# A change to a kernel

A Trainium2 kernel in Tile. Each change is traced through the code before it is run; then its result is given, and at the end why.

## The inputs

From the reference program:

~~~python
kernel_name = 'mk_macaron_d2_jaxref_r4_6c9dce'
~~~

The reference program's inputs, by name, type and shape:

~~~text
L0_attn_x: float32 [2, 2048, 256]
L0_attn_W_in: float32 [256, 512]
L0_attn_conv_w: float32 [256, 1, 3]
L0_attn_W_B: float32 [256, 16]
L0_attn_W_C: float32 [256, 16]
L0_attn_W_delta: float32 [256, 256]
L0_attn_delta_base: float32 [256]
L0_attn_W_tau: float32 [256, 256]
L0_attn_A_log: float32 [256, 16]
L0_attn_W_out: float32 [256, 256]
L0_ffn_w_gate: float32 [704, 256]
L0_ffn_w_up: float32 [704, 256]
L0_ffn_w_down: float32 [256, 704]
L1_attn_W_qkv: float32 [256, 3072]
L1_attn_W_o1: float32 [1024, 256]
L1_attn_W_o2: float32 [256, 256]
L1_attn_gamma: float32 [256]
L1_ffn_Wg: float32 [256, 16]
L1_ffn_bg: float32 [16]
L1_ffn_W1: float32 [16, 256, 1024]
L1_ffn_b1: float32 [16, 1024]
L1_ffn_W2: float32 [16, 1024, 256]
L1_ffn_b2: float32 [16, 256]
~~~

## The kernel

This version passes the check below. Parts that the changes do not touch are left out, as marked.

~~~python
from contextlib import ExitStack
import concourse.bass as bass
import concourse.tile as tile
from concourse import mybir
from concourse._compat import with_exitstack
# ... lines 6 to 15 stand in the diff
KD = D // P
W = 512
NG = B * L // W
GT = W // P
TPB = L // P
GPB = L // W
FF = 704
FFH = FF // 2
NFF = (FF + P - 1) // P
FPB = 16
FPW = KD * FF
NS = 16
NE, CAP, HID = 16, 256, 1024
NH = HID // P
HEADS, HD = 16, 64
INNER = HEADS * HD
# ... lines 32 to 34 left out
class Block:
    def __init__(self, ctx, tc, a):
        self.ctx, self.tc, self.nc, self.a = ctx, tc, tc.nc, a
        nc = self.nc
        cp = ctx.enter_context(tc.tile_pool(name="const", bufs=1))
        self.cp = cp
        self.small = ctx.enter_context(tc.tile_pool(name="small", bufs=4))
        self.ident = cp.tile([P, P], F32, name="ident")
        nc.gpsimd.memset(self.ident, 1.0)
        nc.gpsimd.affine_select(
            out=self.ident, in_=self.ident, compare_op=ALU.is_equal, fill=0.0,
            base=0, pattern=[[-1, P]], channel_multiplier=1,
# ... lines 47 to 56 stand in the diff
        for j, s in enumerate(srcs):
            st = self.small.tile([P, 6], F32, name="bst")
            nc.vector.bn_stats(st, s)
            nc.vector.bn_aggr(mv[:, j, :], st)
        ve = self.small.tile([P, n], F32, name="ve")
        nc.vector.tensor_scalar(ve, mv[:, :, 1], EPS, None, ALU.add)
        rs = self.small.tile([P, n], F32, name="rs")
        nc.gpsimd.tensor_tensor(rs, ve, self.nhalf[:, :n], ALU.pow)
        return mv, rs
    def ln_apply(self, dst, src, st, j):
        mv, rs = st
        self.nc.vector.tensor_scalar(
            dst, src, mv[:, j, 0:1], rs[:, j : j + 1], ALU.subtract, ALU.mult
        )
    def transpose(self, out, in_):
        n = in_.shape[0]
        self.nc.tensor.transpose(out, in_, self.ident[:n, :n])
    def mm(self, out, pairs):
        for i, (lhsT, rhs) in enumerate(pairs):
            self.nc.tensor.matmul(out, lhsT, rhs, start=i == 0, stop=i == len(pairs) - 1)
    def fp4(self, pool, src, n):
# ... lines 78 to 83 left out
        def new(name):
            return pool.tile([P, f], F32, name=f"{name}{f}")[:n]
        scale = self.small.tile([P, FPW // FPB], F32, name="fscale")
        amax = self.small.tile([P, FPW // FPB], F32, name="famax")
        sc, am, stt = scale[:n, :nb], amax[:n, :nb], nc.vector.scalar_tensor_tensor
        nc.vector.tensor_reduce(am, blocks(src), axis=AX.X, op=ALU.max, apply_absolute_value=True)
# ... lines 90 to 94 left out
        rec = self.small.tile([P, FPW // FPB], F32, name="frec")
        nc.vector.reciprocal(rec[:n, :nb], scale[:n, :nb])
        half = self.small.tile([P, FPW // FPB], F32, name="fhalf")
# ... lines 98 to 101 left out
        hi, lo = new("fhi"), new("flo")
# ... lines 103 to 117 left out
    def ffn_weights(self, wp):
# ... lines 119 to 122 left out
        with self.tc.tile_pool(name="fw", bufs=1) as sp, self.tc.tile_pool(
            name="fwp", bufs=4, space=PSUM
        ) as pp:
            whole = FF // P
            for name, dst in (("L0_ffn_w_gate", self.wgT), ("L0_ffn_w_up", self.wuT)):
                for r0, m, n in ((0, whole, P), (whole * P, 1, FF - whole * P)):
                    raw = sp.tile([P, whole, D], F32, name="fwraw")[:n, :m, :]
# ... lines 130 to 133 left out
                    for r in range(m):
                        ps = pp.tile([P, KD, P], F32, name="fwt")
                        for k in range(KD):
                            at = r * D + k * P
                            self.transpose(ps[:, k, :n], q[:, at : at + P])
                        at = r0 + r * P
                        nc.scalar.copy(dst[:, :, at : at + n], ps[:, :, :n])
            raw = sp.tile([P, KD, FF], F32, name="fwraw2")
# ... lines 142 to 145 left out
            for c in range(NFF):
                n = min(P, FF - c * P)
                ps = pp.tile([P, KD, P], F32, name="fwt")
                for r in range(KD):
                    at = r * FF + c * P
                    self.transpose(ps[:n, r, :], q[:, at : at + n])
                nc.scalar.copy(self.wdT[:n, c, :], ps[:n].rearrange("p r d -> p (r d)"))
    def ffn(self):
        nc = self.nc
        with self.tc.tile_pool(name="ff", bufs=3) as sp, self.tc.tile_pool(
# ... lines 156 to 166 stand in the diff
                for k in range(KD):
                    self.transpose(ps[:, k, :], xq[:, k * P : (k + 1) * P])
                xT = sp.tile([P, KD, P], F32, name="fxT")
                nc.scalar.copy(xT, ps[:, :KD, :])
                h = sp.tile([P, FF], F32, name="fh")
                for hf in range(2):
                    cols = slice(hf * FFH, (hf + 1) * FFH)
                    pg = pp.tile([P, FFH], F32, name="fpg")
# ... lines 175 to 181 left out
            def second(i, h):
                hq = self.fp4(sp, h, P)
                hT = sp.tile([P, NFF, P], F32, name="fhT")
                for c0 in range(0, NFF, GT):
                    ps = pp.tile([P, GT, P], F32, name="ftr")
                    for c in range(c0, min(NFF, c0 + GT)):
                        n = min(P, FF - c * P)
                        self.transpose(ps[:n, c - c0, :], hq[:, c * P : c * P + n])
                        if n < P:
                            nc.scalar.copy(hT[:n, c, :], ps[:n, c - c0, :])
                    whole = min(FF // P, c0 + GT)
                    nc.scalar.copy(hT[:, c0:whole, :], ps[:, : whole - c0, :])
# ... lines 194 to 202 stand in the diff
                for j in range(GT):
                    held.append(first(g * GT + j, xq[:, j * D : (j + 1) * D]))
                    if len(held) > 2:
                        second(*held.pop(0))
                xq = ahead
            for h in held:
                second(*h)
    def mamba(self):
        nc, a, tc = self.nc, self.a, self.tc
        with ExitStack() as cx:
            wp = cx.enter_context(tc.tile_pool(name="mw", bufs=1))
            bp = cx.enter_context(tc.tile_pool(name="mb", bufs=1))
            sp = cx.enter_context(tc.tile_pool(name="ms", bufs=2))
            pp = cx.enter_context(tc.tile_pool(name="mp", bufs=2, space=PSUM))
            py = cx.enter_context(tc.tile_pool(name="mpy", bufs=1, space=PSUM))
            def rows(name, n):
                t = wp.tile([P, KD, n], F32, name=f"m{name}")
                src = a[f"L0_attn_{name}"]
# ... lines 221 to 243 left out
            nc.vector.tensor_scalar(ah, am, 0.5, None, ALU.mult)
            tiny = wp.tile([P, 1], F32, name="mtiny")
            nc.vector.memset(tiny, 1e-6)
            sel = wp.tile([2 * NS, 2 * NS, P], F32, name="msel")
            nc.gpsimd.memset(sel, 1.0)
            nc.gpsimd.affine_select(
                out=sel, in_=sel, compare_op=ALU.is_equal, fill=0.0,
                base=0, pattern=[[-1, 2 * NS], [0, P]], channel_multiplier=1,
# ... lines 252 to 268 stand in the diff
                            ps,
                            [(w_in[:, k, m * P : (m + 1) * P], xT[:, k, :]) for k in range(KD)],
                        )
                        if m < KD:
                            nc.scalar.copy(raw[:, m, 1 + g * W : 1 + (g + 1) * W], ps)
                        else:
                            nc.scalar.activation(
                                gate[:, m - KD, g * W : (g + 1) * W], ps, AF.Silu
                            )
            def convolve(raw, val):
                for g in range(GPB):
                    for k in range(KD):
                        c = sp.tile([P, W], F32, name="mcv")
                        at = [raw[:, k, g * W + o : g * W + o + W] for o in range(3)]
# ... lines 283 to 319 left out
            def scan(b, g, bc, delta, dv, gate, carry):
                cols = slice(g * W, (g + 1) * W)
                ys = [py.tile([P, W], F32, name=f"my{k}") for k in range(KD)]
                for s in range(NS):
# ... lines 324 to 329 left out
                    for k in range(KD):
# ... lines 331 to 343 left out
                        nc.gpsimd.tensor_tensor(th, th, bs, ALU.mult)
                        nc.vector.tensor_tensor_scan(
                            h, ea, th, carry[:, k, one] if g else 0.0, ALU.mult, ALU.add
                        )
                        nc.gpsimd.tensor_copy(carry[:, k, one], h[:, W - 1 : W])
                        nc.vector.tensor_tensor(hc, h, pc, ALU.mult)
                        nc.tensor.matmul(ys[k], self.ident, hc, start=s == 0, stop=s == NS - 1)
                yg = sp.tile([P, KD, W], F32, name="myg", bufs=1)
# ... lines 352 to 363 stand in the diff
                val = bp.tile([P, KD, L], F32, name="mval")
                carry = bp.tile([P, KD, NS], F32, name="mcarry")
                nc.gpsimd.memset(raw[:, :, 0:1], 0.0)
                nc.gpsimd.memset(raw[:, :, L + 1 : L + 2], 0.0)
                project(b, raw, gate)
                convolve(raw, val)
                ahead = steps(0, val)
# ... lines 371 to 377 stand in the diff
            wp = cx.enter_context(tc.tile_pool(name="ew", bufs=1))
            sp = cx.enter_context(tc.tile_pool(name="es", bufs=3))
            pp = cx.enter_context(tc.tile_pool(name="ep", bufs=2, space=PSUM))
            pl = cx.enter_context(tc.tile_pool(name="epl", bufs=1, space=PSUM))
            def load(e):
                w1 = sp.tile([P, KD, HID], F32, name="ew1")
                nc.sync.dma_start(out=w1, in_=a["L1_ffn_W1"][e].rearrange("(k p) h -> p k h", p=P))
                w2 = sp.tile([P, NH, D], F32, name="ew2")
                nc.sync.dma_start(out=w2, in_=a["L1_ffn_W2"][e].rearrange("(k p) d -> p k d", p=P))
                b2 = sp.tile([P, D], F32, name="eb2")
                nc.sync.dma_start(out=b2, in_=a["L1_ffn_b2"][e].partition_broadcast(P))
                return w1, w2, b2
# ... lines 390 to 409 left out
            slots = iota("eslots", CAP, 0, 1, 0)
# ... lines 411 to 413 left out
            before = wp.tile([P, P], F32, name="ebefore")
            nc.gpsimd.memset(before, 1.0)
            nc.gpsimd.affine_select(
                out=before, in_=before, compare_op=ALU.is_gt, fill=0.0,
                base=0, pattern=[[1, P]], channel_multiplier=-1,
            )
            ones = wp.tile([P, P], F32, name="eones")
# ... lines 421 to 431 stand in the diff
                        self.transpose(ps[:, k, :], xn[:, k * P : (k + 1) * P])
                    xT = sp.tile([P, KD, P], F32, name="exT")
                    nc.scalar.copy(xT, ps)
                    self.mm(plog[:, i, :], [(xT[:, k, :], wg[:, k, :]) for k in range(KD)])
            def by_tile(t):
                return t.unsqueeze(2).to_broadcast([P, NT, NE])
            def by_expert(t):
                return t.unsqueeze(1).to_broadcast([P, NT, NE])
            def new(name, n=NE):
                return wp.tile([P, NT, n] if n else [P, NT], F32, name=name)
# ... lines 442 to 450 left out
            gate = new("egate", 0)
# ... lines 452 to 455 left out
            flat = one.rearrange("p t e -> p (t e)")
# ... lines 457 to 491 left out
            for e in range(NE):
# ... lines 493 to 495 left out
                xT = sp.tile([P, KD, CAP], F32, name="exeT")
# ... lines 497 to 514 left out
                for c in range(CAP // P):
                    ps = pp.tile([P, D], F32, name="epy")
                    self.mm(
                        ps, [(hT[:, h, c * P : (c + 1) * P], w2[:, h, :]) for h in range(NH)]
                    )
                    y = sp.tile([P, D], F32, name="ey")
                    nc.vector.tensor_tensor(y, ps, b2, ALU.add)
# ... lines 522 to 767 stand in the diff
        aps[name] = nc.dram_tensor(
            f"in_{name}", v.shape, mybir.dt.from_np(v.dtype), kind="ExternalInput"
        ).ap()
    out = nc.dram_tensor("out_x", (B * L, D), F32, kind="ExternalOutput").ap()
    with tile.TileContext(nc) as tc:
        macaron(tc, aps, out)
    r = run_bass_kernel_spmd(nc, [arrays], core_ids=[0])
    return r.results[0]["out_x"].reshape(B, L, D)
~~~

## The check

Each version is built for the chip and then run in the instruction-level simulator with its race detector on. The run must end, and the outputs must be finite and agree with the reference within bounds. A version can fail by a data race, a semaphore race, a deadlock, NaN or inf, wrong values, a read of memory that it has not written, or a refusal by the build. The simulator fills memory that was never written with NaN and refuses most reads of bytes that still belong to an earlier tile. Tile gives a tile its slot at its first write; tiles of one tag take their slots in the order in which the code first writes them, while other ready work may be reordered; a deadlock over slots is found when the kernel is built.

## Change 1, to the kernel above

~~~diff
--- before.py
+++ after.py
@@ -6,10 +6,13 @@
 F32 = mybir.dt.float32
 I32 = mybir.dt.int32
 U32 = mybir.dt.uint32
+F32R = mybir.dt.float32r
+BF16 = mybir.dt.bfloat16
 AF = mybir.ActivationFunctionType
 ALU = mybir.AluOpType
 AX = mybir.AxisListType
 PSUM = bass.MemoryType.PSUM
+DRAM = bass.MemoryType.DRAM
 P = 128
 B, L, D = 2, 2048, 256
 NT = B * L // P
@@ -47,10 +50,41 @@
         )
         self.nhalf = cp.tile([P, GT], F32, name="nhalf")
         nc.gpsimd.memset(self.nhalf, -0.5)
-        self.x = [cp.tile([P, D], F32, name=f"x{i}") for i in range(NT)]
         flat = a["L0_attn_x"].flatten_outer_dims()
-        for i in range(NT):
-            nc.sync.dma_start(out=self.x[i], in_=flat[i * P : (i + 1) * P, :])
+        self.xg = [flat[g * W : (g + 1) * W, :] for g in range(NG)]
+        self.dram = ctx.enter_context(tc.tile_pool(name="xd", bufs=1, space=DRAM))
+        self.part = 0
+    def next_x(self, out):
+        self.part += 1
+        if out is None:
+            self.xo = [self.dram.tile([W, D], F32, name=f"xd{self.part}_{g}") for g in range(NG)]
+        else:
+            self.xo = [out[g * W : (g + 1) * W, :] for g in range(NG)]
+    def load_x(self, pool, g, **kw):
+        x = pool.tile([P, GT, D], F32, name="xg", **kw)
+        self.nc.sync.dma_start(out=x, in_=self.xg[g].rearrange("(j p) d -> p j d", p=P))
+        return x
+    def store_x(self, g, x):
+        self.nc.sync.dma_start(out=self.xo[g].rearrange("(j p) d -> p j d", p=P), in_=x)
+    def move(self, out, in_):
+        self.nc.sync.dma_start(out=out.bitcast(F32), in_=in_.bitcast(F32))
+    def split(self, hi, lo, src):
+        self.nc.scalar.copy(hi, src)
+        self.nc.vector.tensor_tensor(lo, src, hi.bitcast(F32), ALU.subtract)
+    def split_weight(self, wp, sp, name, n):
+        raw = sp.tile([P, KD, n], F32, name=f"{name}raw", bufs=1)
+        self.nc.sync.dma_start(out=raw, in_=self.a[name].rearrange("(k p) n -> p k n", p=P))
+        hi = wp.tile([P, KD, n], F32R, name=f"{name}hi")
+        lo = wp.tile([P, KD, n], F32R, name=f"{name}lo")
+        self.split(hi, lo, raw)
+        return hi, lo
+    def mm3(self, out, pairs):
+        n = len(pairs)
+        for i, ((l_hi, l_lo), (r_hi, r_lo)) in enumerate(pairs):
+            for o, (l, r) in enumerate(((l_hi, r_hi), (l_hi, r_lo), (l_lo, r_hi))):
+                self.nc.tensor.matmul(
+                    out, l, r, start=i == 0 and o == 0, stop=i == n - 1 and o == 2
+                )
     def ln_stats(self, srcs):
         nc, n = self.nc, len(srcs)
         mv = self.small.tile([P, n, 2], F32, name="mv")
@@ -156,11 +190,11 @@
             name="ffp", bufs=2, space=PSUM
         ) as pp:
             def quantized(g):
-                tiles = range(g * GT, (g + 1) * GT)
-                st = self.ln_stats([self.x[i] for i in tiles])
+                xg = xgs[g] = self.load_x(sp, g)
+                st = self.ln_stats([xg[:, j, :] for j in range(GT)])
                 xn = sp.tile([P, GT, D], F32, name="fxn", bufs=2)
-                for j, i in enumerate(tiles):
-                    self.ln_apply(xn[:, j, :], self.x[i], st, j)
+                for j in range(GT):
+                    self.ln_apply(xn[:, j, :], xg[:, j, :], st, j)
                 return self.fp4(sp, xn.rearrange("p j d -> p (j d)"), P)
             def first(i, xq):
                 ps = pp.tile([P, GT, P], F32, name="ftr")
@@ -194,9 +228,11 @@
                 po = pp.tile([P, D], F32, name="fpo")
                 ks = [(c, min(P, FF - c * P)) for c in range(NFF)]
                 self.mm(po, [(hT[:n, c, :], self.wdT[:n, c, :]) for c, n in ks])
-                nc.vector.scalar_tensor_tensor(
-                    self.x[i], po, 0.5, self.x[i], ALU.mult, ALU.add
-                )
+                x = xgs[i // GT][:, i % GT, :]
+                nc.vector.scalar_tensor_tensor(x, po, 0.5, x, ALU.mult, ALU.add)
+                if i % GT == GT - 1:
+                    self.store_x(i // GT, xgs[i // GT])
+            xgs = {}
             held, xq = [], quantized(0)
             for g in range(NG):
                 ahead = quantized(g + 1) if g + 1 < NG else None
@@ -252,17 +288,17 @@
             )
             def project(b, raw, gate):
                 for g in range(GPB):
-                    tiles = range((b * GPB + g) * GT, (b * GPB + g + 1) * GT)
-                    st = self.ln_stats([self.x[i] for i in tiles])
+                    xg = xgs[g] = self.load_x(bp, b * GPB + g, bufs=GPB)
+                    st = self.ln_stats([xg[:, j, :] for j in range(GT)])
                     xT = sp.tile([P, KD, W], F32, name="mxT", bufs=1)
-                    for j, i in enumerate(tiles):
+                    for j in range(GT):
                         xn = sp.tile([P, D], F32, name="mxn")
-                        self.ln_apply(xn, self.x[i], st, j)
+                        self.ln_apply(xn, xg[:, j, :], st, j)
                         ps = pp.tile([P, KD, P], F32, name="mg")
                         for k in range(KD):
                             self.transpose(ps[:, k, :], xn[:, k * P : (k + 1) * P])
                         nc.scalar.copy(xT[:, :, j * P : (j + 1) * P], ps)
-                        nc.gpsimd.tensor_tensor(self.x[i], self.x[i], xn, ALU.add)
+                        nc.gpsimd.tensor_tensor(xg[:, j, :], xg[:, j, :], xn, ALU.add)
                     for m in range(2 * KD):
                         ps = pp.tile([P, W], F32, name="mg")
                         self.mm(
@@ -352,12 +388,14 @@
                 for k in range(KD):
                     nc.vector.tensor_tensor(yg[:, k, :], gate[:, k, cols], ys[k], ALU.mult)
                 for j in range(GT):
-                    i = (b * GPB + g) * GT + j
+                    x = xgs[g][:, j, :]
                     ps = pp.tile([P, D], F32, name="mg")
                     self.mm(
                         ps, [(yg[:, k, j * P : (j + 1) * P], w_out[:, k, :]) for k in range(KD)]
                     )
-                    nc.vector.tensor_tensor(self.x[i], self.x[i], ps, ALU.add)
+                    nc.vector.tensor_tensor(x, x, ps, ALU.add)
+                self.store_x(b * GPB + g, xgs[g])
+            xgs = {}
             for b in range(B):
                 raw = bp.tile([P, KD, L + 2], F32, name="mraw")
                 gate = bp.tile([P, KD, L], F32, name="mgate")
@@ -371,7 +409,7 @@
                 for g in range(GPB):
                     now, ahead = ahead, steps(g + 1, val) if g + 1 < GPB else None
                     scan(b, g, *now, gate, carry)
-    def moe(self, out=None):
+    def moe(self):
         nc, a, tc = self.nc, self.a, self.tc
         with ExitStack() as cx:
             dp = cx.enter_context(tc.tile_pool(name="ed", bufs=1, space=bass.MemoryType.DRAM))
@@ -421,11 +459,12 @@
             nc.gpsimd.memset(ones, 1.0)
             plog = pl.tile([P, NT, NE], F32, name="eplog")
             for g in range(NG):
-                tiles = range(g * GT, (g + 1) * GT)
-                st = self.ln_stats([self.x[i] for i in tiles])
-                for j, i in enumerate(tiles):
+                xg = self.load_x(sp, g)
+                st = self.ln_stats([xg[:, j, :] for j in range(GT)])
+                for j in range(GT):
+                    i = g * GT + j
                     xn = sp.tile([P, D], F32, name="exn")
-                    self.ln_apply(xn, self.x[i], st, j)
+                    self.ln_apply(xn, xg[:, j, :], st, j)
                     nc.sync.dma_start(out=xn_d[i * P : (i + 1) * P, :], in_=xn)
                     ps = pp.tile([P, KD, P], F32, name="eg")
                     for k in range(KD):
@@ -522,246 +561,396 @@
                     r = e * CAP + c * P
                     nc.sync.dma_start(out=y_d[r : r + P, :], in_=y)
             for i in range(NT):
+                if i % GT == 0:
+                    xg = self.load_x(sp, i // GT)
+                x = xg[:, i % GT, :]
                 y = sp.tile([P, D], F32, name="eyg")
                 nc.gpsimd.indirect_dma_start(
                     out=y, out_offset=None, in_=y_d,
                     in_offset=bass.IndirectOffsetOnAxis(ap=rowi[:, i : i + 1], axis=0),
                     bounds_check=NE * CAP - 1, oob_is_err=False,
                 )
-                nc.vector.scalar_tensor_tensor(
-                    self.x[i], y, gate[:, i : i + 1], self.x[i], ALU.mult, ALU.add
-                )
-                if out is not None:
-                    self.store(out, i)
-    def store(self, out, i):
-        self.nc.sync.dma_start(out=out[i * P : (i + 1) * P, :], in_=self.x[i])
+                nc.vector.scalar_tensor_tensor(x, y, gate[:, i : i + 1], x, ALU.mult, ALU.add)
+                if i % GT == GT - 1:
+                    self.store_x(i // GT, xg)
     def attention(self):
+        slots = 2 * HEADS // 2
+        with self.tc.tile_pool(name="ad", bufs=1, space=DRAM) as dp:
+            qk = [
+                [dp.tile([slots, P, L], F32R, name=f"aqk{b}{o}") for o in range(2)]
+                for b in range(B)
+            ]
+            vd = [dp.tile([L, HEADS, 2 * HD], F32R, name=f"avd{b}") for b in range(B)]
+            self.attn_project(qk, vd)
+            self.attn_heads(qk, vd, dp)
+    def attn_project(self, qk, vd):
         nc, a, tc = self.nc, self.a, self.tc
         wqkv = a["L1_attn_W_qkv"].rearrange("(k p) n -> p k n", p=P)
+        half = HD // 2
+        with ExitStack() as cx:
+            wp = cx.enter_context(tc.tile_pool(name="pw", bufs=1))
+            sp = cx.enter_context(tc.tile_pool(name="ps", bufs=2))
+            pq = cx.enter_context(tc.tile_pool(name="pq", bufs=4, space=PSUM))
+            pt = cx.enter_context(tc.tile_pool(name="pt", bufs=2, space=PSUM))
+            rope = wp.tile([P, TPB, 3, half], F32, name="prope")
+            nc.sync.dma_start(out=rope, in_=a["rope"].rearrange("(t p) o d -> p t o d", p=P))
+            w_hi = wp.tile([P, KD, 3 * INNER], F32R, name="pwhi")
+            w_lo = wp.tile([P, KD, 3 * INNER], F32R, name="pwlo")
+            for c in range(3 * INNER // W):
+                cols = slice(c * W, (c + 1) * W)
+                raw = sp.tile([P, KD, W], F32, name="pwraw")
+                nc.sync.dma_start(out=raw, in_=wqkv[:, :, cols])
+                self.split(w_hi[:, :, cols], w_lo[:, :, cols], raw)
+            for b in range(B):
+                for g in range(GPB):
+                    xg = self.load_x(sp, b * GPB + g)
+                    st = self.ln_stats([xg[:, j, :] for j in range(GT)])
+                    for j in range(GT):
+                        i = g * GT + j
+                        tok = slice(i * P, (i + 1) * P)
+                        xn = sp.tile([P, D], F32, name="pxn")
+                        self.ln_apply(xn, xg[:, j, :], st, j)
+                        ps = pt.tile([P, KD, P], F32, name="ptx")
+                        for k in range(KD):
+                            self.transpose(ps[:, k, :], xn[:, k * P : (k + 1) * P])
+                        x_hi = sp.tile([P, KD, P], F32R, name="pxhi")
+                        x_lo = sp.tile([P, KD, P], F32R, name="pxlo")
+                        self.split(x_hi, x_lo, ps)
+                        xs = [(x_hi[:, k, :], x_lo[:, k, :]) for k in range(KD)]
+                        t_hi = sp.tile([P, 4, GT, P], F32R, name="pthi")
+                        t_lo = sp.tile([P, 4, GT, P], F32R, name="ptlo")
+                        vt = sp.tile([P, HEADS, 2, HD], F32R, name="pvt")
+                        for c in range(3 * INNER // W):
+                            cols = slice(c * W, (c + 1) * W)
+                            ps = pq.tile([P, W], F32, name="pqkv")
+                            self.mm3(
+                                ps, [(xs[k], (w_hi[:, k, cols], w_lo[:, k, cols])) for k in range(KD)]
+                            )
+                            if c < 4:
+                                h = ps.rearrange("p (h o d) -> p h o d", o=2, d=half)
+                                def table(o, shape):
+                                    t = rope[:, i, o, :]
+                                    while len(t.shape) < len(shape):
+                                        t = t.unsqueeze(1)
+                                    return t.to_broadcast(shape)
+                                t1 = sp.tile([P, W], F32, name="pt1")
+                                t2 = sp.tile([P, W], F32, name="pt2")
+                                v1 = t1.rearrange("p (h o d) -> p h o d", o=2, d=half)
+                                v2 = t2.rearrange("p (h o d) -> p h o d", o=2, d=half)
+                                nc.vector.tensor_tensor(v1, h, table(0, h.shape), ALU.mult)
+                                for o in range(2):
+                                    nc.vector.tensor_tensor(
+                                        v2[:, :, o, :], h[:, :, 1 - o, :],
+                                        table(1 + o, [P, W // HD, half]), ALU.mult,
+                                    )
+                                nc.gpsimd.tensor_tensor(t1, t1, t2, ALU.add)
+                                pr = pt.tile([P, GT, P], F32, name="ptr")
+                                for t in range(GT):
+                                    self.transpose(pr[:, t, :], t1[:, t * P : (t + 1) * P])
+                                self.split(t_hi[:, c], t_lo[:, c], pr)
+                            else:
+                                c0 = (c - 4) * (W // HD)
+                                hs = slice(c0, c0 + W // HD)
+                                v = ps.rearrange("p (h d) -> p h d", d=HD)
+                                self.split(vt[:, hs, 1, :], vt[:, hs, 0, :], v)
+                        for o, t in enumerate((t_hi, t_lo)):
+                            self.move(
+                                out=qk[b][o].rearrange("s p t -> p s t")[:, :, tok],
+                                in_=t.rearrange("p c s t -> p (c s) t"),
+                            )
+                        self.move(
+                            out=vd[b][tok], in_=vt.rearrange("p h o d -> p h (o d)")
+                        )
+    def attn_heads(self, qk, vd, dp):
+        nc, a, tc = self.nc, self.a, self.tc
         with ExitStack() as cx:
             wp = cx.enter_context(tc.tile_pool(name="aw", bufs=1))
             sp = cx.enter_context(tc.tile_pool(name="as", bufs=2))
-            pp = cx.enter_context(tc.tile_pool(name="ap", bufs=2, space=PSUM))
-            cos = wp.tile([P, L], F32, name="acos")
-            nc.sync.dma_start(out=cos, in_=a["rope_cos"])
-            sin = wp.tile([P, L], F32, name="asin")
-            nc.sync.dma_start(out=sin, in_=a["rope_sin"])
-            wo1 = wp.tile([P, INNER // P, D], F32, name="awo1")
-            nc.sync.dma_start(out=wo1, in_=a["L1_attn_W_o1"].rearrange("(k p) n -> p k n", p=P))
-            wo2 = wp.tile([P, KD, D], F32, name="awo2")
-            nc.sync.dma_start(out=wo2, in_=a["L1_attn_W_o2"].rearrange("(k p) n -> p k n", p=P))
+            pmx = cx.enter_context(tc.tile_pool(name="apm", bufs=2, space=PSUM))
+            psc = cx.enter_context(tc.tile_pool(name="aps", bufs=3, space=PSUM))
+            po_ = cx.enter_context(tc.tile_pool(name="apo", bufs=2, space=PSUM))
+            pg = cx.enter_context(tc.tile_pool(name="apg", bufs=1, space=PSUM))
             gamma = wp.tile([P, D], F32, name="agamma")
             nc.sync.dma_start(out=gamma, in_=a["L1_attn_gamma"].partition_broadcast(P))
-            mqk = wp.tile([P, P], F32, name="amqk")
-            mkq = wp.tile([P, P], F32, name="amkq")
+            wo1 = a["L1_attn_W_o1"].rearrange("(k p) n -> p k n", p=P)
+            wo2 = self.split_weight(wp, sp, "L1_attn_W_o2", D)
+            ib = wp.tile([P, P], BF16, name="aib")
+            nc.vector.tensor_copy(ib, self.ident)
+            mqk = wp.tile([P, P], BF16, name="amqk")
+            mkq = wp.tile([P, P], BF16, name="amkq")
             for m, sign in ((mqk, 1), (mkq, -1)):
                 nc.gpsimd.memset(m, 0.0)
                 nc.gpsimd.affine_select(
                     out=m, in_=m, compare_op=ALU.is_ge, fill=NEG,
                     base=0, pattern=[[-sign, P]], channel_multiplier=sign,
                 )
-            def normed(b):
-                xT = wp.tile([P, KD, L], F32, name="axT")
-                for g in range(GPB):
-                    tiles = range((b * GPB + g) * GT, (b * GPB + g + 1) * GT)
-                    st = self.ln_stats([self.x[i] for i in tiles])
-                    for j, i in enumerate(tiles):
-                        xn = sp.tile([P, D], F32, name="axn")
-                        self.ln_apply(xn, self.x[i], st, j)
-                        ps = pp.tile([P, KD, P], F32, name="ag")
-                        for k in range(KD):
-                            self.transpose(ps[:, k, :], xn[:, k * P : (k + 1) * P])
-                        at = g * W + j * P
-                        nc.scalar.copy(xT[:, :, at : at + P], ps)
-                return xT
-            def values(xT, q):
-                wv = sp.tile([P, KD, 4 * HD], F32, name="awv")
-                c0 = 2 * INNER + q * 4 * HD
-                nc.sync.dma_start(out=wv, in_=wqkv[:, :, c0 : c0 + 4 * HD])
-                v = wp.tile([P, TPB, 2, 3, HD], F32, name="av")
-                nc.gpsimd.memset(v[:, :, :, 1, :], 1.0)
-                for j in range(TPB):
-                    ps = pp.tile([P, 2, 2, HD], F32, name="ag")
-                    self.mm(
-                        ps.rearrange("p a b d -> p (a b d)"),
-                        [(xT[:, k, j * P : (j + 1) * P], wv[:, k, :]) for k in range(KD)],
-                    )
-                    nc.vector.tensor_copy(v[:, j, :, 0, :], ps[:, :, 0, :])
-                    nc.vector.tensor_copy(v[:, j, :, 2, :], ps[:, :, 1, :])
-                return v
-            def queries_keys(xT, h):
-                w = sp.tile([P, KD, 2, HD], F32, name="awqk")
-                for o in range(2):
-                    c0 = o * INNER + h * HD
-                    nc.sync.dma_start(out=w[:, :, o, :], in_=wqkv[:, :, c0 : c0 + HD])
-                qT = sp.tile([HD + 1, L], F32, name="aqT")
-                kT = sp.tile([HD + 1, L], F32, name="akT")
-                nc.gpsimd.memset(kT[HD : HD + 1, :], 1.0)
-                for g in range(GPB):
-                    cols = slice(g * W, (g + 1) * W)
-                    ps = pp.tile([P, W], F32, name="ag")
-                    self.mm(
-                        ps,
-                        [
-                            (w[:, k, :, :].rearrange("p o d -> p (o d)"), xT[:, k, cols])
-                            for k in range(KD)
-                        ],
-                    )
-                    t1 = sp.tile([P, W], F32, name="at1")
-                    t2 = sp.tile([P, W], F32, name="at2")
-                    nc.vector.tensor_tensor(t1, ps, cos[:, cols], ALU.mult)
-                    for o in range(0, P, HD):
-                        lo, hi = slice(o, o + HD // 2), slice(o + HD // 2, o + HD)
-                        nc.vector.tensor_tensor(t2[lo], ps[hi], sin[hi, cols], ALU.mult)
-                        nc.vector.tensor_tensor(t2[hi], ps[lo], sin[lo, cols], ALU.mult)
-                    nc.vector.tensor_tensor(qT[:HD, cols], t1[:HD], t2[:HD], ALU.add)
-                    nc.vector.tensor_tensor(kT[:HD, cols], t1[HD:], t2[HD:], ALU.add)
-                return qT, kT
-            def greatest(qT, kT):
+            sets = []
+            for s in range(2):
+                q1 = wp.tile([P, L], F32R, name=f"aq1{s}")
+                q2 = wp.tile([HD + 2, L], F32R, name=f"aq2{s}")
+                k1 = wp.tile([P, L], F32R, name=f"ak1{s}")
+                k2 = wp.tile([HD + 2, L], F32R, name=f"ak2{s}")
+                v = wp.tile([P, TPB, 3, HD], F32R, name=f"av{s}")
+                nc.gpsimd.memset(k2[HD : HD + 2, :].bitcast(F32), 1.0)
+                nc.gpsimd.memset(v[:, :, 2, :].bitcast(F32), 1.0)
+                sets.append((q1, q2, k1, k2, v))
+            rd = [dp.tile([2, W], F32, name=f"ard{s}") for s in range(4)]
+            heads = [(b, h) for b in range(B) for h in range(HEADS)]
+            def load(n):
+                b, h = heads[n]
+                q1, q2, k1, k2, v = sets[n % 2]
+                row = slice(h % 2 * HD, h % 2 * HD + HD)
+                hi, lo = qk[b]
+                qs, ks = h // 2, (HEADS + h) // 2
+                ld = self.move
+                ld(out=q1[:HD], in_=hi[qs, row, :])
+                ld(out=k1[:HD], in_=hi[ks, row, :])
+                ld(out=q1[HD:], in_=lo[qs, row, :])
+                ld(out=k1[HD:], in_=hi[ks, row, :])
+                ld(out=q2[:HD], in_=hi[qs, row, :])
+                ld(out=k2[:HD], in_=lo[ks, row, :])
+                ld(
+                    out=v[:, :, :2, :].rearrange("p j o d -> p j (o d)"),
+                    in_=vd[b][:, h, :].rearrange("(j p) d -> p j d", p=P),
+                )
+            def greatest(n):
+                q1, q2, k1, _, _ = sets[n % 2]
                 mx = sp.tile([P, TPB, GPB], F32, name="amx")
                 nc.gpsimd.memset(mx, -3.0e38)
-                for i in range(TPB):
-                    q = qT[:HD, i * P : (i + 1) * P]
-                    for c in range(i // GT + 1):
-                        n = min(W, (i + 1) * P - c * W)
-                        diagonal = c == i // GT
-                        ps = pp.tile([P, W], F32, name="as1")
-                        nc.tensor.matmul(
-                            ps[:, :n], q, kT[:HD, c * W : c * W + n], start=True, stop=not diagonal
+                for g in range(GPB):
+                    for i in range(g * GT, (g + 1) * GT):
+                        for c in range(g + 1):
+                            w = min(W, (i + 1) * P - c * W)
+                            ps = pmx.tile([P, W], F32, name="apm")
+                            nc.tensor.matmul(
+                                ps[:, :w], q1[:, i * P : (i + 1) * P], k1[:, c * W : c * W + w],
+                                start=True, stop=c < g,
+                            )
+                            if c == g:
+                                nc.tensor.matmul(ps[:, w - P : w], ib, mqk, start=False, stop=True)
+                            nc.vector.reduce_max(mx[:, i, c : c + 1], ps[:, :w], axis=AX.X)
+                            yield
+                    tiles = slice(g * GT, (g + 1) * GT)
+                    neg = sp.tile([P, GT], F32, name="aneg")
+                    nc.vector.tensor_reduce(
+                        neg, mx[:, tiles, : g + 1], axis=AX.X, op=ALU.max, negate=True
+                    )
+                    parts = sp.tile([P, 2, GT], F32R, name="aparts")
+                    nc.vector.tensor_copy(parts[:, 0, :], neg)
+                    nc.vector.tensor_tensor(
+                        parts[:, 1, :], neg, parts[:, 0, :].bitcast(F32), ALU.subtract
+                    )
+                    ps = pg.tile([P, W], F32, name="apg")
+                    self.transpose(
+                        ps[: 2 * GT, :P], parts.rearrange("p o t -> p (o t)").bitcast(F32)
+                    )
+                    negT = sp.tile([2 * GT, P], F32R, name="anegT")
+                    nc.vector.tensor_copy(negT, ps[: 2 * GT, :P])
+                    for o in range(2):
+                        self.move(
+                            out=q2[HD + o : HD + o + 1, g * W : (g + 1) * W].rearrange(
+                                "o (t p) -> o t p", p=P
+                            ),
+                            in_=negT[o * GT : (o + 1) * GT, :],
                         )
-                        if diagonal:
-                            nc.tensor.matmul(
-                                ps[:, n - P : n], self.ident, mqk, start=False, stop=True
-                            )
-                        nc.vector.reduce_max(mx[:, i, c : c + 1], ps[:, :n], axis=AX.X)
-                neg = sp.tile([P, TPB], F32, name="aneg")
-                nc.vector.tensor_reduce(neg, mx, axis=AX.X, op=ALU.max, negate=True)
-                ps = pp.tile([P, P], F32, name="ag")
-                self.transpose(ps[:TPB, :], neg)
-                negT = sp.tile([TPB, P], F32, name="anegT")
-                nc.scalar.copy(negT, ps[:TPB, :])
-                nc.sync.dma_start(
-                    out=qT[HD : HD + 1, :].rearrange("o (t p) -> o t p", p=P), in_=negT
-                )
-            def attend(qT, kT, v, h, oT):
-                pair, odd = h % 4 // 2, h % 2
-                vals, sums = (slice(HD, P), slice(0, HD)) if odd else (slice(0, HD), slice(HD, P))
+            later = []
+            state = {}
+            def attend(n):
+                b, h = heads[n]
+                q1, q2, k1, k2, v = sets[n % 2]
+                odd = h % 2
+                units = [(g, j) for g in range(GPB) for j in range((g + 1) * GT)]
                 def scores(g, j):
                     off = max(0, j - g * GT) * P
-                    ps = pp.tile([P, W], F32, name="as2")
+                    cols = slice(g * W + off, (g + 1) * W)
+                    keys = slice(j * P, (j + 1) * P)
                     diagonal = j >= g * GT
+                    ps = psc.tile([P, W], F32, name="aps")
                     nc.tensor.matmul(
-                        ps[:, off:], kT[:, j * P : (j + 1) * P],
-                        qT[:, g * W + off : (g + 1) * W], start=True, stop=not diagonal,
+                        ps[:, off:], k1[:, keys], q1[:, cols], start=True, stop=False
+                    )
+                    nc.tensor.matmul(
+                        ps[:, off:], k2[:, keys], q2[:, cols], start=False, stop=not diagonal
                     )
                     if diagonal:
                         nc.tensor.matmul(
-                            ps[:, off : off + P], self.ident, mkq, start=False, stop=True
+                            ps[:, off : off + P], ib, mkq, start=False, stop=True
                         )
-                    e = sp.tile([P, W], F32, name="ae", bufs=4)
-                    nc.scalar.activation(e[:, off:], ps[:, off:], AF.Exp)
-                    return e, off
-                for g in range(GPB):
-                    n = (g + 1) * GT
-                    po = pp.tile([P, W], F32, name="ao")
-                    ahead = [scores(g, 0), scores(g, 1)]
-                    for j in range(n):
-                        e, off = ahead.pop(0)
-                        if j + 2 < n:
-                            ahead.append(scores(g, j + 2))
-                        lhsT = v[:, j, pair, odd : odd + 2, :].rearrange("p s d -> p (s d)")
-                        nc.tensor.matmul(
-                            po[:, off:], lhsT, e[:, off:], start=j == 0, stop=j == n - 1
+                    e_hi = sp.tile([P, W], F32R, name="aehi", bufs=4)
+                    e_lo = sp.tile([P, W], F32R, name="aelo", bufs=4)
+                    nc.scalar.activation(ps[:, off:], ps[:, off:], AF.Exp, scale=HD**-0.5)
+                    nc.scalar.copy(e_hi[:, off:], ps[:, off:])
+                    nc.vector.tensor_tensor(
+                        e_lo[:, off:], ps[:, off:], e_hi[:, off:].bitcast(F32), ALU.subtract
+                    )
+                    return e_hi[:, off:], e_lo[:, off:], off
+                ahead = []
+                for u, (g, j) in enumerate(units):
+                    while len(ahead) < 3 and u + len(ahead) < len(units):
+                        ahead.append(scores(*units[u + len(ahead)]))
+                    if j == 0:
+                        po = po_.tile([P, W], F32, name="apo")
+                    e_hi, e_lo, off = ahead.pop(0)
+                    v_hi = v[:, j, 1:, :].rearrange("p o d -> p (o d)")
+                    nc.tensor.matmul(po[:, off:], v_hi, e_hi, start=j == 0, stop=False)
+                    nc.tensor.matmul(po[:HD, off:], v[:, j, 0, :], e_hi, start=False, stop=False)
+                    nc.tensor.matmul(
+                        po[:, off:], v_hi, e_lo, start=False, stop=j == (g + 1) * GT - 1
+                    )
+                    if j == (g + 1) * GT - 1:
+                        if not odd and g == 0:
+                            state["u"] = sp.tile([P, L], F32, name="au")
+                        u_ = state["u"]
+                        cols = slice(g * W, (g + 1) * W)
+                        if odd:
+                            t = sp.tile([P, W], F32, name="auo")
+                        else:
+                            t = u_[:, cols]
+                        nc.scalar.copy(t, po)
+                        sm = sp.tile([P, GT], F32, name=f"asm{odd}{g}")
+                        state[odd, g] = sm
+                        nc.sync.dma_start(
+                            out=sm, in_=t[HD : HD + 1, :].rearrange("o (p t) -> o p t", t=GT)
                         )
+                        if odd:
+                            nc.sync.dma_start(out=u_[HD:, cols], in_=t[:HD, :])
+                            later.append([4, invert(state[0, g], sm, u_, b, h // 2, g)])
+                    yield
+            def invert(s0, s1, u, b, pair, g):
+                def do():
+                    r = sp.tile([P, 2, GT], F32, name="ar")
+                    for o, s in enumerate((s0, s1)):
+                        nc.vector.reciprocal(r[:, o, :], s)
+                    d = rd[g]
                     rec = sp.tile([P, W], F32, name="arec")
-                    nc.vector.reciprocal(rec[vals], po[sums])
-                    nc.vector.tensor_tensor(
-                        oT[vals, g * W : (g + 1) * W], po[vals], rec[vals], ALU.mult
-                    )
-            def project(acc, oT, pair):
-                for g in range(GPB):
+                    nc.sync.dma_start(out=d.rearrange("o (p t) -> p o t", t=GT), in_=r)
+                    for o in range(2):
+                        nc.sync.dma_start(
+                            out=rec[o * HD : (o + 1) * HD, :], in_=d[o].partition_broadcast(HD)
+                        )
+                    later.append([5, normalize(u, rec, b, pair, g)])
+                return do
+            def normalize(u, rec, b, pair, g):
+                def do():
+                    t = sp.tile([P, W], F32, name="at")
+                    nc.gpsimd.tensor_tensor(t, u[:, g * W : (g + 1) * W], rec, ALU.mult)
+                    o_hi = sp.tile([P, W], F32R, name="aohi")
+                    o_lo = sp.tile([P, W], F32R, name="aolo")
+                    nc.scalar.copy(o_hi, t)
+                    nc.gpsimd.tensor_tensor(o_lo, t, o_hi.bitcast(F32), ALU.subtract)
+                    later.append([3, project(o_hi, o_lo, b, pair, g)])
+                return do
+            def project(o_hi, o_lo, b, pair, g):
+                def do():
+                    if g == 0:
+                        raw = sp.tile([P, D], F32, name="awr")
+                        nc.sync.dma_start(out=raw, in_=wo1[:, pair, :])
+                        w_hi = sp.tile([P, D], F32R, name="awhi")
+                        w_lo = sp.tile([P, D], F32R, name="awlo")
+                        self.split(w_hi, w_lo, raw)
+                        state["w"] = w_hi, w_lo
+                        if pair == 0:
+                            state["acc"] = wp.tile([P, KD, L], F32, name="aacc")
+                    w_hi, w_lo = state["w"]
+                    acc = state["acc"]
                     cols = slice(g * W, (g + 1) * W)
                     for m in range(KD):
-                        ps = pp.tile([P, W], F32, name="ag")
-                        self.mm(ps, [(wo1[:, pair, m * P : (m + 1) * P], oT[:, cols])])
+                        ms = slice(m * P, (m + 1) * P)
+                        ps = pg.tile([P, W], F32, name="apg")
+                        self.mm3(ps, [((w_hi[:, ms], w_lo[:, ms]), (o_hi, o_lo))])
                         if pair == 0:
                             nc.vector.tensor_copy(acc[:, m, cols], ps)
                         else:
                             nc.vector.tensor_tensor(acc[:, m, cols], acc[:, m, cols], ps, ALU.add)
-            def finish(b, acc):
-                for g in range(GPB):
-                    tiles = range((b * GPB + g) * GT, (b * GPB + g + 1) * GT)
+                    if pair == HEADS // 2 - 1:
+                        later.append([2, finish(acc, b, g)])
+                return do
+            def finish(acc, b, g):
+                def do():
                     at = acc[:, :, g * W : (g + 1) * W]
-                    nc.scalar.activation(at, at, AF.Relu)
-                    outs = []
+                    a_hi = sp.tile([P, KD, W], F32R, name="aahi", bufs=1)
+                    a_lo = sp.tile([P, KD, W], F32R, name="aalo", bufs=1)
+                    nc.scalar.activation(a_hi, at, AF.Relu)
+                    nc.vector.scalar_tensor_tensor(
+                        a_lo, at, 0.0, a_hi.bitcast(F32), ALU.max, ALU.subtract
+                    )
+                    xg = self.load_x(sp, b * GPB + g, bufs=1)
+                    y = sp.tile([P, GT, D], F32, name="ay", bufs=1)
                     for j in range(GT):
-                        ps = pp.tile([P, D], F32, name="ag")
-                        self.mm(
-                            ps, [(at[:, k, j * P : (j + 1) * P], wo2[:, k, :]) for k in range(KD)]
+                        ps = pg.tile([P, W], F32, name="apg")
+                        js = slice(j * P, (j + 1) * P)
+                        self.mm3(
+                            ps[:, :D],
+                            [
+                                ((a_hi[:, k, js], a_lo[:, k, js]), (wo2[0][:, k, :], wo2[1][:, k, :]))
+                                for k in range(KD)
+                            ],
                         )
-                        y = sp.tile([P, D], F32, name="ay", bufs=GT + 1)
-                        nc.scalar.copy(y, ps)
-                        outs.append(y)
-                    st = self.ln_stats(outs)
-                    for j, i in enumerate(tiles):
-                        self.ln_apply(outs[j], outs[j], st, j)
-                        nc.gpsimd.tensor_tensor(outs[j], outs[j], gamma, ALU.mult)
-                        nc.gpsimd.tensor_tensor(self.x[i], self.x[i], outs[j], ALU.add)
-            for b in range(B):
-                xT = normed(b)
-                acc = wp.tile([P, KD, L], F32, name="aacc")
-                held = v = oT = None
-                for h in range(HEADS + 1):
-                    if h < HEADS:
-                        qT, kT = queries_keys(xT, h)
-                        greatest(qT, kT)
-                        new = qT, kT, h
-                    if held:
-                        hq, hk, hh = held
-                        if hh % 4 == 0:
-                            v = values(xT, hh // 4)
-                        if hh % 2 == 0:
-                            oT = sp.tile([P, L], F32, name="aoT")
-                        attend(hq, hk, v, hh, oT)
-                        if hh % 2:
-                            project(acc, oT, hh // 2)
-                    held = new
-                finish(b, acc)
+                        nc.scalar.copy(y[:, j, :], ps[:, :D])
+                    st = self.ln_stats([y[:, j, :] for j in range(GT)])
+                    for j in range(GT):
+                        self.ln_apply(y[:, j, :], y[:, j, :], st, j)
+                        nc.gpsimd.tensor_tensor(y[:, j, :], y[:, j, :], gamma, ALU.mult)
+                    nc.gpsimd.tensor_tensor(xg, xg, y, ALU.add)
+                    self.store_x(b * GPB + g, xg)
+                return do
+            def catch_up(step=1):
+                for item in later:
+                    item[0] -= step
+                while later and later[0][0] <= 0:
+                    later.pop(0)[1]()
+                    if step == 1:
+                        break
+            LEAD = 14
+            total = TPB // GT * (GPB + 1) * GT // 2 * len(heads)
+            per = total // len(heads)
+            def maxima():
+                for n in range(len(heads)):
+                    yield from greatest(n)
+            def attends():
+                for n in range(len(heads)):
+                    if n + 2 < len(heads):
+                        pass
+                    yield from attend(n)
+                    if n + 2 < len(heads):
+                        load(n + 2)
+            load(0)
+            load(1)
+            mxs, ats = maxima(), attends()
+            for _ in range(LEAD):
+                next(mxs)
+            for _ in ats:
+                next(mxs, None)
+                catch_up()
+            next(mxs, None)
+            while later:
+                catch_up(100)
 @with_exitstack
 def macaron(ctx: ExitStack, tc: tile.TileContext, a: dict, out: bass.AP, stages=ALL):
     blk = Block(ctx, tc, a)
-    stages = list(stages)
-    last_moe = bool(stages) and stages[-1] == "moe"
+    n = len(stages)
     with ExitStack() as wx:
         if "ffn" in stages:
             blk.ffn_weights(wx.enter_context(tc.tile_pool(name="fwt", bufs=1)))
-        while stages and stages[0] in ("ffn", "mamba"):
-            getattr(blk, stages.pop(0))()
-    while stages:
-        s = stages.pop(0)
-        if s == "moe":
-            blk.moe(out if not stages else None)
-        else:
-            blk.attention()
-    if not last_moe:
-        for i in range(NT):
-            blk.store(out, i)
+        for i, s in enumerate(stages):
+            if s not in ("ffn", "mamba"):
+                wx.close()
+            blk.next_x(out if i == n - 1 else None)
+            getattr(blk, "attention" if s == "attn" else s)()
+            blk.xg = blk.xo
 def rope_tables():
     import numpy as np
     inv = (1.0 / np.float32(10000.0) ** (np.arange(0, HD, 2, dtype=np.float32) / np.float32(HD)))
     ang = np.arange(L, dtype=np.float32)[:, None] * inv.astype(np.float32)[None, :]
-    c, s = np.cos(ang).T, np.sin(ang).T
-    cos = np.concatenate([c, c]).astype(np.float32)
-    sin = np.concatenate([s, -s]).astype(np.float32)
-    scale = np.float32(HD**-0.5)
-    return np.concatenate([cos * scale, cos]), np.concatenate([sin * scale, sin])
+    c, s = np.cos(ang).astype(np.float32), np.sin(ang).astype(np.float32)
+    return np.stack([c, -s, s], axis=1)
 def kernel(**inputs):
     import numpy as np
     import concourse.bacc as bacc
     from concourse.bass_utils import run_bass_kernel_spmd
     nc = bacc.Bacc("TRN2", target_bir_lowering=False, num_devices=1)
     given = {k: np.ascontiguousarray(v) for k, v in inputs.items()}
-    given["rope_cos"], given["rope_sin"] = rope_tables()
+    given["rope"] = rope_tables()
     arrays, aps = {}, {}
     for name, v in given.items():
         arrays[f"in_{name}"] = v
~~~

### Trace

**1. Inventory, in diff order.**
- Header: adds F32R, BF16 and DRAM.
- Block: the SBUF-resident `x{i}` tiles go. `next_x`, `load_x`, `store_x` move the residual through DRAM tiles `xd{part}_{g}`; `move`, `split`, `split_weight`, `mm3` are new.
- ffn: tag `xg` with 3 slots, dict `xgs`, and a store at each group's last tile.
- mamba: `xg` with `bufs=GPB` (4) in `bp`, and a store after each scan.
- moe: `xg` loaded twice per group, stored at each group's end.
- attention: `attn_project` (rope table, w hi/lo, PSUM tags `pqkv`, `ptx`, `ptr`) and `attn_heads` (two sets q1,q2,k1,k2,v; PSUM `apm`, `aps`, `apo`, `apg`; queue `later`; generators `maxima` and `attends`; `LEAD = 14`).
- macaron: loops over stages and closes `wx` early. Rope tables become [L, 3, 32].

**2. ffn slots.** Can `quantized(g + 1)` take the slot of a group still needed? At the start of iteration g, `held` has the last two tiles of g-1. Iteration g-1 popped the last two of g-2 at j=0 and j=1, and its `store_x(g-2)` was issued there. Live groups are g-1, g, g+1, which is three, against `bufs=3`. At g=0 nothing is held. At g=7 `ahead` is None and the final loop stores group 7.

**3. mamba and moe.** Four loads per batch fill four slots. Batch 1's loads come after `scan(0, 3)` and its `self.store_x(b * GPB + g, xgs[g])`. `xgs = {}` is bound before `project` is called. In moe, `if i % GT == 0` loads and `i % GT == GT - 1` stores. Reads use `self.xg` and writes use `self.xo`, different tensors, handed over by `blk.xg = blk.xo`.

**4. attn_project.** Banks: `pqkv` 4, `ptx` 2, `ptr` 2, total 8. Column blocks c=0..3 give slots c*4+t: 0..7 for q, 8..15 for k, matching `qs = h // 2` and `ks = (HEADS + h) // 2`. `h` has shape [128, 8, 2, 32]; `rope[:, i, 0, :]` is broadcast to it. The low half gets high × -s and the high half gets low × s, the same rotation as the removed code. Each Vector product reads one PSUM tensor and one SBUF tensor. The Trainium skill's PSUM page allows Vector at most one tensor input from PSUM, so these are legal. `vt` holds lo at 0 and hi at 1, read later as `v[:, j, 0, :]` and `v[:, j, 1:, :]`.

**5. attn_heads space and algebra.** Banks: 2+3+2+1 = 8. SBUF: sets 2 × (4×8+12) = 88 KiB, `aacc` 16, e tiles 16, `au` 16, and the rest about 50; roughly 190 KiB, well clear of 208. q1=[hi;lo] against k1=[hi;hi], plus q2=[hi;neg parts] against k2=[lo;ones], gives the score minus the maximum, scaled inside Exp. Accumulation in `po` starts with `off` 0, so its first write covers the whole bank. Both masks have the right orientation for their use.

**6. Who writes q2 rows 64 and 65?** `load` writes `q2[:HD]` only. The initial memsets touch `k2` and `v`, never `q2`. The sole writer of rows 64:66 is in `greatest`:
`out=q2[HD + o : HD + o + 1, g * W : (g + 1) * W]`, placed after the yields of group g. The reader is `scores`: `k2[:, keys], q2[:, cols]`, all 66 rows. Question: does every read follow its write in program order?

**7. Counting the writer.** `greatest` yields once per (i, c): groups have 4, 8, 12, 16 units, cumulative 4, 12, 24, 40. The write for group g runs on the resume after its last yield: next number 5, 13, 25 and 41 for g=0..3 of head 0.

**8. Counting the reader.** `attend` has units 4, 8, 12, 16; groups begin at unit indices 0, 4, 12, 24. At step u, `while len(ahead) < 3` appends up to `units[u+2]`. Thus group 1 is first scored at u=2, group 2 at u=10, group 3 at u=22.
The driver performs 14 nexts, then `for _ in ats: next(mxs, None)` adds one after each step. Step u therefore runs with 14+u nexts done.
- u=0, group 0: 14 against 5, written.
- u=2, group 1: 16 against 13, written.
- u=10, group 2: 24 against 25, not written.
- u=22, group 3: 36 against 41, not written.

**9. Could dependency tracking repair it?** Tile orders a read after writes traced before it. Here the write of columns 1024:1536 is traced after the read, so it becomes a write-after-read. Head 0 uses set 0, whose rows 64:66 in these columns have no earlier writer. Head 1 uses set 1 and has the same counts, since each head takes 40 units on both sides. From head 2 on, rows hold the maxima of head n-2; subtracting a stale number cancels in the normalization unless Exp leaves range, so the certain fault is in the first two heads.

**10. What the read meets.** The set tiles sit in SBUF after the pools of earlier stages have closed. The unwritten bytes are either NaN fill or still recorded under an earlier tile; the matmul with `k2`'s ones consumes them. With NaN fill, the PSUM result and Exp would be NaN too, but the read comes first.

**11. Remaining places.** `load(n + 2)` comes after `attend(n)`; by then `greatest` is 14 units into n+1 and works on the other set, so no live q1 or k1 is replaced. In `invert`, `state[0, g]` is set by the even head before the odd one. Whether the builder accepts the `bitcast(F32)` memsets feeding F32R matmuls is not settled by printed lines.

**12. Weighing.** The fault in steps 7 to 9 follows from trace order and occurs on every schedule. The expected first failure is the matmul read of `q2[64:66, 1024:]` for head 0 before any write, a never-written or foreign-tile read; NaN would be only its consequence.

Verdict before the run: it reads memory that it has not written, or goes out of bounds (chance of passing: 4 in 100).

### Result

The version read memory that it had not written, or went out of bounds.

~~~text
RuntimeError: Attempt to read data for sbuf tensor aq20_18142 (id: 3679) accessed memory that's potentially conflicting with
  - pwhi_14305 (line 597, id: 3151)
~~~

## Trying a fix

Steps 7 to 9 found it: `aq20` is set 0's `q2`, read in rows 64:66 before `greatest` writes them; `pwhi` is the earlier tile under those bytes. Groups 1, 2, 3 need `LEAD` at least 11, 15, 19; `LEAD = 14` is short.

~~~diff
--- before.py
+++ after.py
@@ -902,5 +902,5 @@
                     if step == 1:
                         break
-            LEAD = 14
+            LEAD = 20
             total = TPB // GT * (GPB + 1) * GT // 2 * len(heads)
             per = total // len(heads)
~~~

With 20, group 2 is scored after 30 nexts against 25 and group 3 after 42 against 41, and the count repeats every 40 units for each head. The new bound is above: `load(n + 2)` must precede `greatest(n + 2)`, which holds up to 40. No tile or bank is added. The remaining risk is a numerical or race fault later in `attend` or `finish`, which the early stop hid. Chance of passing: 85 in 100.

The patched version passed the check.

The run confirms that a lead of 20 lets the whole program end with outputs within bounds and no race reported; it was not run on a chip. The patch cures the order itself. It gives up no part of the change: the maxima and the attends still interleave, with six more `next(mxs)` before the first attend. At group 3 the margin is one resume, and no printed line checks it.

## Why change 1 failed

Tile orders a read after the writes traced before it, so each resume of `greatest` that writes `q2` must precede the first `scores` of that group. Before the change, `greatest(qT, kT)` ran whole before that head's `attend`.

A chip would compute wrong values, by the code (not run): in groups 2 and 3, early key tiles take leftover rows and later ones the new maximum, and unequal shifts do not cancel.

The trace in hindsight. The forecast before the run was right. Steps 6 to 8 decided it, and their counts hold. Step 9 is false in "subtracting a stale number cancels in the normalization": the write lands after only part of a group is scored. Group 2 mixes shifts between key tile 0 and the rest, group 3 between tiles 0 to 4 and the rest. Its "the certain fault is in the first two heads" fails with it: the 14-unit lead is constant, so every head from 2 on mixes head n-2's maxima with its own. Only the never-written read is confined to the first two heads. The first result settles step 10's alternative: the bytes still belonged to an earlier tile, not NaN fill. Step 11's doubt about the bitcast memsets is settled too, since the patched version was built and passed.

To carry over. Where two Python generators interleave a producer and a consumer that looks ahead, count the producer's resumes against the consumer's furthest look-ahead at each group boundary. Check too whether a late write falls in the middle of a softmax row, because a shift cancels only if all keys share it.
